# A change to a kernel

A Trainium2 kernel in raw Bass. Each change is traced through the code before it is run; then its result is given, and at the end why.

## The inputs

From the reference program:

~~~python
kernel_name = 'mk_gnn_ffn_d2_gnn_r32_17fb08'
~~~

The reference program's inputs, by name, type and shape:

~~~text
x: float32 [3125, 256]
src: int32 [50000]
dst: int32 [50000]
edge_type_64: int32 [50000]
L0_gnn_W: float32 [256, 256]
L0_gnn_a_src: float32 [8, 32]
L0_gnn_a_dst: float32 [8, 32]
L0_gnn_bias: float32 [256]
L0_ffn_Wr: float32 [256, 8]
L0_ffn_br: float32 [8]
L0_ffn_W1: float32 [8, 256, 512]
L0_ffn_b1: float32 [8, 512]
L0_ffn_W2: float32 [8, 512, 256]
L0_ffn_b2: float32 [8, 256]
L0_ffn_gamma: float32 [256]
L0_ffn_beta: float32 [256]
L1_gnn_query_emb: float32 [256]
L1_gnn_Wq: float32 [256, 256]
L1_gnn_bq: float32 [256]
L1_gnn_Wk: float32 [256, 256]
L1_gnn_bk: float32 [256]
L1_gnn_Wv: float32 [256, 256]
L1_gnn_bv: float32 [256]
L1_gnn_rel_w: float32 [64, 64]
L1_gnn_Wo: float32 [256, 256]
L1_gnn_bo: float32 [256]
L1_gnn_gamma: float32 [256]
L1_gnn_beta: float32 [256]
L1_ffn_router_w: float32 [32, 256]
L1_ffn_router_b: float32 [32]
L1_ffn_W1: float32 [32, 256, 64]
L1_ffn_b1: float32 [32, 64]
L1_ffn_W2: float32 [32, 64, 256]
L1_ffn_b2: float32 [32, 256]
~~~

## The kernel

This version passes the check below. Parts that the changes do not touch are left out, as marked.

~~~python
from contextlib import ExitStack
import numpy as np
import concourse.bass as bass
from concourse import mybir
F32 = mybir.dt.float32
BF16 = mybir.dt.bfloat16
I32 = mybir.dt.int32
U32 = mybir.dt.uint32
ALU = mybir.AluOpType
ACT = mybir.ActivationFunctionType
AX_X = mybir.AxisListType.X
P = 128
# ... lines 13 to 23 left out
BATCH = 16
STEPS = -(-(TILES + WIN - 1) // (2 * BATCH)) * 2 * BATCH
# ... lines 26 to 39 left out
class Chain:
    def __init__(self, eng, sem, count=0):
        self.eng, self.sem, self.count, self.at = eng, sem, count, None
    def enter(self, i, per, trips, first=0):
        self.entered, self.per, self.trips = self.count, per, trips
        self.at = None if isinstance(i, int) else self.count + (i * per if not first else i * per - first * per)
    def leave(self):
        assert self.count - self.entered == self.per, (self.sem, self.count - self.entered, self.per)
        if self.at is not None:
            self.count, self.at = self.entered + self.per * self.trips, None
    def value(self):
        return self.count if self.at is None else self.at + (self.count - self.entered)
# ... lines 52 to 75 left out
def allocate(ctx, nc, k):
    def dram(name, shape, dt):
        return nc.dram_tensor(name, shape, dt).ap()
    def sb(name, shape, dt=F32):
        return ctx.enter_context(nc.sbuf_tensor(name, shape, dt))
    k.dve_steps = ctx.enter_context(nc.semaphore("dve_steps"))
# ... lines 82 to 85 left out
    k.edge_rows = dram("edge_rows", [TROWS, 3 * P], I32)
# ... lines 87 to 91 left out
    k.step_win = dram("step_win", [1, STEPS], I32)
# ... lines 93 to 105 left out
    k.src_col = sb("src_col", [P, STEPS], I32)
    k.win_row = sb("win_row", [1, STEPS + BATCH], I32)
# ... lines 108 to 114 left out
def steps_of_edges(nc, k, a):
    with ExitStack() as ctx:
        def sb(name, shape, dt=F32):
            return ctx.enter_context(nc.sbuf_tensor(name, shape, dt))
        def sem(name):
            return ctx.enter_context(nc.semaphore(name))
        tiles = sb("tiles", [TP, TC, 3, P], I32)
        ends_i = sb("ends_i", [TP, 2, TC], I32)
# ... lines 123 to 133 left out
        tile_i = sb("tile_i", [SP, SC], I32)
        win_f = sb("win_f", [SP, SC])
        win_i = sb("win_i", [SP, SC], I32)
        win_x = sb("win_x", [SP, SC])
        rows = sb("rows", [SP, SC, 3, P], I32)
# ... lines 139 to 164 left out
        def _(pool):
# ... lines 166 to 213 left out
            for c4 in range(SC):
                pool.indirect_dma_start(out=rows[:, c4, :, :].rearrange("p a e -> p (a e)"), out_offset=None,
                                        in_=k.edge_rows[:, :],
                                        in_offset=bass.IndirectOffsetOnAxis(ap=tile_i[:, c4:c4 + 1], axis=0)
                                        ).then_inc(gathered, 16)
        @block.vector
        def _(v):
# ... lines 221 to 274 left out
            c.inc(v.tensor_copy(k.src_col[:, :], ps_b[:, 0:STEPS]))
# ... lines 276 to 306 left out
        def _(sp):
            for j, name in enumerate(("dst", "src", "edge_type_64")):
# ... lines 309 to 314 left out
            for j, name in enumerate(("dst", "src", "edge_type_64")):
# ... lines 316 to 357 left out
        self.before, self.turns = k.ln_rounds + turn + 1, turns
# ... lines 359 to 380 left out
def project_first(nc, k, a):
    with ExitStack() as ctx:
        def sb(name, shape, dt=F32):
            return ctx.enter_context(nc.sbuf_tensor(name, shape, dt))
        def ps(name, shape):
            return ctx.enter_context(nc.psum_tensor(name, shape, F32))
        def sem(name):
            return ctx.enter_context(nc.semaphore(name))
# ... lines 389 to 426 left out
        def _(sp):
# ... lines 428 to 433 left out
            def trip(i):
                for n, (lo, hi) in enumerate(LOTS):
                    wait(sp, h_ready, i * UNR + hi)
                    sp.dma_start(k.h_rows[bass.ds((i * UNR + lo) * P, (hi - lo) * P), :]
# ... lines 438 to 442 left out
        def _(v):
# ... lines 444 to 451 left out
            def trip(i):
                c.enter(i, Norm.LINKS, WROUNDS - 1, first=1)
# ... lines 454 to 479 left out
                act.copy(h[:, j, :], ps_h[j % 2][:, :]).then_inc(h_copied, 1)
                wait(act, h_copied, i * UNR + (j + 1))
                act.copy(ad[:, i * UNR + j, :], h[:, j, R0:RW]).then_inc(h_ready, 1)
            h_copied = sem("h0_copied")
            def trip(i):
                norm.on_scalar(act, i, k.eps)
                turn(i, 0)
                for j in range(1, UNR):
                    turn(i, j)
                    take(i, j - 1)
                take(i, UNR - 1)
            rounds(act, WROUNDS, trip)
        @block.tensor
        def _(pe):
            pe.wait_ge(loaded, all_loaded)
            for c in range(DC):
                for dc in range(DC):
                    mm = pe.transpose(ps_w[:, dc, c * P:(c + 1) * P], w[:, c, dc * P:(dc + 1) * P], k.ident[:, :])
            mm.then_inc(wt, 1)
            pe.wait_ge(abl, 4)
            for dc in range(DC):
                for c in range(DC):
                    mm = pe.matmul(ps_a[:, dc, :], w[:, c, dc * P:(dc + 1) * P],
                                   ablk[:, c, :, :].rearrange("p j h -> p (j h)"),
                                   start=(c == 0), stop=(c == DC - 1))
            mm.then_inc(wt, 1)
            pe.wait_ge(wxr, 2)
            def turn(i, j):
                wait(pe, normed, i * UNR + (j + 1))
                if j >= 2:
                    wait(pe, xt_ready, i * UNR + (j - 1))
                else:
                    wait(pe, xt_ready, i * UNR)
                for c in range(DC):
                    mm = pe.transpose(ps_t[j % 2][:, c, :], xn[:, j, c * P:(c + 1) * P], k.ident[:, :])
                mm.then_inc(turned, 1)
            def multiply(i, j):
                wait(pe, xt_ready, i * UNR + (j + 1))
                wait(pe, h_ready, i * UNR + max(j - 1, 0))
                for c in range(DC):
                    mm = pe.matmul(ps_h[j % 2][:, :], xt[:, j, c, :], wx[:, c, :], start=(c == 0), stop=(c == DC - 1))
                mm.then_inc(mm_done, 1)
            def trip(i):
                turn(i, 0)
                for j in range(1, UNR):
                    turn(i, j)
                    multiply(i, j - 1)
                multiply(i, UNR - 1)
            rounds(pe, WROUNDS, trip)
class Layer:
    def __init__(self, H, F, R, ring, messages, sums, values):
        self.H, self.F, self.R = H, F, R
        self.ring = ring
        self.messages, self.sums, self.values = messages, sums, values
        self.value_column = self.R // (2 * D) * D
        self.PH = BATCH * H
FIRST = Layer(H0, F0, R0, 3, (0, R0), (D, R0), (0, D))
SECOND = Layer(H1, F1, R1, 2, (D - H1, R1), (0, H1), (H1, H1 + D))
GROUP = 4
GROUPS = BATCH // GROUP
BATCHES = STEPS // BATCH
QP = 2
PAIRS = BATCH // QP
def edges(nc, k, L, ctx, accs):
    H, F, PH = L.H, L.F, L.PH
    first = L is FIRST
    mlo, mhi = L.messages
    MW = mhi - mlo
    hsel, hselT, mask, cuts = ((k.hsel8, k.hselT8, k.mask8, k.step_cut8) if first
                               else (k.hsel4, k.hselT4, k.mask4, k.step_cut4))
    rows_of = k.h_rows if first else k.kv_rows
    n = "e0_" if first else "e1_"
    def sb(name, shape, dt=F32):
        return ctx.enter_context(nc.sbuf_tensor(n + name, shape, dt))
    def ps(name, shape):
        return ctx.enter_context(nc.psum_tensor(n + name, shape, F32))
    def sem(name):
        return ctx.enter_context(nc.semaphore(n + name))
    R = L.ring
    two = range(2)
    ring = range(R)
    PARTS = 1 if first else 2
    g = [sb(f"rows{b}", [P, BATCH, L.R]) for b in ring]
    src_i = [sb(f"src{b}", [P, BATCH], I32) for b in ring]
    rel = [sb(f"rel{b}", [P, BATCH * P], BF16) for b in ring]
    cut = [sb(f"cut{b}", [PH, P + 4]) for b in ring]
    to_dst = [sb(f"to_dst{b}", [P, BATCH * P], BF16) for b in ring]
    HOTS = 4 if first else 2
    of_dst = [sb(f"of_dst{b}", [P, GROUP, P]) for b in range(HOTS)]
    sc = sb("scores", [P, BATCH, H])
    sc2 = sb("scores2", [P, P // H, H])
    fwd = sb("fwd", [PH, P])
    bwd = sb("bwd", [PH, P])
    diff = sb("diff", [PH, P])
    prob = sb("prob", [P, P])
    tip = sb("tip", [P, 2, BATCH])
    run = [sb(f"run{b}", [H, BATCH + 1]) for b in ring]
    join_back = sb("join_back", [H, BATCH])
    back = sb("back", [H, BATCH + 1])
    ctxt = sb("ctxt", [H, 2, BATCH])
    new_max = sb("new_max", [H, 1])
    fall = sb("fall", [H, 1])
    factor = sb("factor", [H, 1])
    diag = sb("diag", [H, H])
    node0 = sb("node0", [H, P])
# ... lines 585 to 594 stand in the diff
    ps_tip = ps_t[0:H, A:A + 2 * BATCH]
    ps_ctx = ps_t[0:PH, A + 2 * BATCH:A + 4 * BATCH]
    ps_fac = ps_t[:, A + 4 * BATCH:A + 4 * BATCH + H]
    if first:
        look = ps("look", [P, BANK])[:, 0:3 * PH].rearrange("p (s j h) -> p s j h", j=3, h=H)
    else:
        typ = [sb(f"typ{b}", [F1, BATCH * P], BF16) for b in ring]
        to_typ = sb("to_typ", [F1, BATCH * P], BF16)
        prod = [sb(f"prod{b}", [P, QP, H * F]) for b in two]
        ps_q = [ps(f"query{b}", [P, QP, D]) for b in two]
        ps_r = [ps(f"relation{b}", [P, BANK])[:, 0:QP * F].rearrange("p (s f) -> p s f", f=F) for b in two]
# ... lines 606 to 612 stand in the diff
    if not first:
        rel_copied = sem("rel_copied")
        rel_added = sem("rel_added")
        BY_POOL = (1, 3, 5, 7)
        rel_sb = sb("relations", [P, QP, F])
    look_used = sem("look_used")
    scored = sem("scored")
    sc_turned = sem("sc_turned")
    tips = sem("tips")
    tips_by_head = sem("tips_by_head")
    fall_ready = sem("fall_ready")
    factor_ready = sem("factor_ready")
    ctx_ready = sem("ctx_ready")
    ctx_back = sem("ctx_back")
    diff_ready = sem("diff_ready")
    prob_ready = sem("prob_ready")
    prob_turned = sem("prob_turned")
    prob_in_rows = sem("prob_in_rows")
    msg_ready = sem("msg_ready")
    hot_ready = sem("hot_ready")
    BY_ACT = range(2, GROUPS) if first else range(GROUPS)
    summed = sem("summed")
    added = sem("added")
    AHEAD = R * BATCH
    ROWS_IN = 16 * BATCH // PARTS
    KR = 16 if first else 32
    block = ctx.enter_context(nc.Block())
    plo = D if first else D - H
    def windows(eng, name):
        sets = []
        def load(m):
            regs = [eng.alloc_register(f"{n}{name}{len(sets)}_{s}") for s in range(BATCH)]
            sets.append(regs)
            eng.load(regs, k.win_row[0:1, bass.ds(m * BATCH, BATCH)])
            return [eng.snap(r, donate=True, min_val=0, max_val=WIN - 1) for r in regs]
        return load
    def after(i, b, d):
        return i + (b + d) // R, (b + d) % R
    def periods(eng, body, first_of, last, chain=None, per=0):
        assert first_of % R == 0
        trips = (last + 1 - first_of) // R
        with eng.Fori(0, trips) as i:
            if chain:
                chain.enter(i, per * R, trips)
            for b in ring:
                body(i + first_of // R if first_of else i, b)
            if chain:
                chain.leave()
        for m in range(first_of + trips * R, last + 1):
            body(m // R, m % R)
    @block.sync
    def _(sp):
        def load_rel(m, b):
            sp.dma_start(rel[b][:, :], k.step_rel[bass.ds(m * BATCH, BATCH), :].rearrange("s e -> (s e)")
                         .partition_broadcast(P)).then_inc(rel_in[b], 16)
# ... lines 668 to 681 stand in the diff
        periods(sp, refill, R, BATCHES - 1)
        sp.wait_ge(diff_ready, BATCHES - R + 1)
        load_rel(BATCHES, BATCHES % R)
    @block.gpsimd
# ... lines 686 to 692 stand in the diff
        pool.memset(ctxt[:, :, :], NEG).then_inc(summed, AHEAD)
# ... lines 694 to 706 stand in the diff
        def add_relations(i, b, chosen):
            keys = g[b][:, :, 0:D].rearrange("p s (h f) -> p s h f", h=H)
            for q in chosen:
                at = slice(q * QP, (q + 1) * QP)
                pool.wait_ge(rows_in[b][q * PARTS // PAIRS], (i + 1) * ROWS_IN)
                pool.wait_ge(rel_copied, (i * R + (b - 1)) * len(BY_POOL) + (BY_POOL.index(q) + 1))
                pool.tensor_tensor(keys[:, at, :, :], keys[:, at, :, :],
                                   rel_sb[:, :, :].unsqueeze(2).to_broadcast([P, QP, H, F]), ALU.add
                                   ).then_inc(rel_added, 1)
        def refill(i, b):
            if not first:
                add_relations(*after(i, b, 1), BY_POOL[:-1])
            for q in range(GROUPS):
                pool.wait_ge(summed, (i * R + b) * BATCH + ((q + 1) * GROUP + AHEAD))
                gather(i + 1, b, q)
                if q == 0 and not first:
                    add_relations(*after(i, b, 1), BY_POOL[-1:])
        for b in ring:
            for q in range(GROUPS):
                gather(0, b, q)
        periods(pool, refill, 0, BATCHES - R - 1)
        if not first:
            add_relations((BATCHES - 1) // R, (BATCHES - 1) % R, BY_POOL)
    @block.vector
    def _(v):
        c = k.chain_on(v)
        def masks(i, b):
            v.wait_ge(rel_in[b], (i + 1) * KR)
            if not first:
                v.tensor_scalar(to_typ[:, :], typ[b][:, :], k.iota_col[0:F1, 0:1], None, ALU.is_equal)
            v.tensor_scalar(to_dst[b][:, :], rel[b][:, :], k.iota_col[:, 0:1], None, ALU.is_equal
                            ).then_inc(masks_ready, 1)
        def scores_first(i, b):
            v.wait_ge(looked, i * R + (b + 1))
            v.wait_ge(rows_in[b][0], (i + 1) * ROWS_IN)
            c.link(v.tensor_reduce(sc[:, :, :], look.rearrange("p s j h -> p s h j"), AX_X, ALU.add))
            c.link(v.tensor_tensor(sc[:, :, :], sc[:, :, :], g[b][:, :, D:D + H], ALU.add))
            v.scalar_tensor_tensor(out=sc2[:, 0:BATCH, :], in0=sc[:, :, :], scalar=0.2, in1=sc[:, :, :],
                                   op0=ALU.mult, op1=ALU.max).then_inc(scored, 1)
        def scores_second(i, b, q, m=None, w=None, adds=()):
            pooled = m is not None and q in BY_POOL
            at = slice(q * QP, (q + 1) * QP)
            keys = g[b][:, at, 0:D].rearrange("p s (h f) -> p s h f", h=H)
            v.wait_ge(looked, (i * R + b) * PAIRS + (q + 1))
            v.wait_ge(rows_in[b][q * PARTS // PAIRS], (i + 1) * ROWS_IN)
            if pooled:
                add(m, adds[:1], w)
                v.wait_ge(rel_added, m * len(BY_POOL) + (BY_POOL.index(q) + 1))
            else:
                c.inc(v.tensor_tensor(keys, keys, ps_r[q % 2].unsqueeze(2).to_broadcast([P, QP, H, F]), ALU.add))
                add(m, adds[:1], w)
                c.wait()
            v.tensor_tensor(prod[q % 2][:, :, :], g[b][:, at, 0:D], ps_q[q % 2][:, :, :], ALU.mult
                            ).then_inc(look_used, 1)
            add(m, adds[1:], w)
            v.wait_ge(look_used, (i * R + b) * PAIRS + (q + 3))
            v.tensor_reduce(sc2[:, at, :], prod[q % 2][:, :, :].rearrange("p s (h f) -> p s h f", h=H), AX_X, ALU.add
                            ).then_inc(scored, 1)
        def scans(b, ini_f, ini_b):
            c.inc(v.tensor_tensor_scan(fwd[:, :], cut[b][:, 0:P], ps_t[0:PH, 0:P], ini_f, ALU.add, ALU.max))
            c.link(v.tensor_tensor_scan(bwd[:, ::-1], cut[b][:, P:0:-1], ps_t[0:PH, P - 1::-1], ini_b,
                                        ALU.add, ALU.max))
        def step_maxima(i, b):
            m = i * R + b
            v.wait_ge(sc_turned, m + 1)
            v.wait_ge(cut_in[b], (i + 1) * 16)
            c.inc(v.tensor_copy(join_back[:, :], k.joined[0:H, 2, bass.ds(m * BATCH, BATCH)]))
            scans(b, NEG, NEG)
            v.tensor_scalar(tip[0:PH, 0, :], mask[:, :], fwd[:, P - 1:P], None, ALU.mult)
            v.tensor_scalar(tip[0:PH, 1, :], mask[:, :], bwd[:, 0:1], None, ALU.mult).then_inc(tips, 1)
        def across_steps(i, b):
            m = i * R + b
            before = run[(b - 1) % R]
            v.wait_ge(tips_by_head, m + 1)
            c.inc(v.tensor_copy(run[b][:, 0:1], before[:, BATCH:BATCH + 1]))
            c.inc(v.tensor_tensor_scan(run[b][:, 1:BATCH + 1], k.joined[0:H, 1, bass.ds(m * BATCH, BATCH)],
                                       ps_tip[:, 0:BATCH], before[:, BATCH:BATCH + 1], ALU.add, ALU.max))
            c.link(v.tensor_tensor_scan(back[:, BATCH - 1::-1], join_back[:, BATCH - 1::-1],
                                        ps_tip[:, 2 * BATCH - 1:BATCH - 1:-1], NEG, ALU.add, ALU.max))
            c.inc(v.tensor_tensor(ctxt[:, 0, :], run[b][:, 0:BATCH], k.joined[0:H, 0, bass.ds(m * BATCH, BATCH)],
                                  ALU.add))
            c.link(v.tensor_tensor(ctxt[:, 1, :], back[:, 1:BATCH + 1],
                                   k.joined[0:H, 0, bass.ds(m * BATCH + 1, BATCH)], ALU.add))
            c.link(v.tensor_tensor(new_max[:, :], back[:, 0:1], ctxt[:, 0, 0:1], ALU.max))
            v.tensor_scalar(fall[:, :], ctxt[:, 0, 0:1], new_max[:, 0:1], -80.0, ALU.subtract, ALU.max
                            ).then_inc(fall_ready, 1)
            v.tensor_scalar(node0[:, :], k.iota_row[0:H, :], rel[b][0:H, 0:1], None, ALU.is_equal)
        def factors(i, b):
            v.wait_ge(factor_ready, i * R + (b + 1))
            v.scalar_tensor_tensor(out=diag[:, :], in0=k.ident[0:H, 0:H], scalar=factor[:, 0:1],
                                   in1=k.ident[0:H, 0:H], op0=ALU.mult, op1=ALU.subtract).then_inc(ctx_ready, 1)
        def differences(i, b, m=0, w=None, adds=()):
            v.wait_ge(ctx_back, i * R + (b + 1))
            c.inc(v.tensor_tensor(ini2[:, :, :], ps_ctx.rearrange("p (j s) -> p j s", j=2),
                                  mask[:, :].unsqueeze(1).to_broadcast([PH, 2, BATCH]), ALU.mult))
            add(m, adds[0:1], w)
            c.wait()
            c.inc(v.tensor_copy(fac[:, :], ps_fac))
            c.inc(v.tensor_reduce(ini[:, :], ini2[:, :, :], AX_X, ALU.add))
            add(m, adds[1:2], w)
            c.wait()
            scans(b, ini[:, 0:1], ini[:, 1:2])
            add(m, adds[2:3], w)
            c.link(v.tensor_tensor(fwd[:, :], fwd[:, :], bwd[:, :], ALU.max))
            v.tensor_tensor(diff[:, :], ps_t[0:PH, 0:P], fwd[:, :], ALU.subtract).then_inc(diff_ready, 1)
        def rescale(m, w):
            v.wait_ge(added, m * BATCH + NB)
            for acc in accs:
                sums = acc[:, w[0], L.sums[0]:L.sums[1]]
                vals = acc[:, w[0], L.values[0]:L.values[1]].rearrange("p (h f) -> p h f", h=H)
                c.inc(v.scalar_tensor_tensor(out=sums, in0=fac[:, :], scalar=1.0, in1=sums,
                                             op0=ALU.add, op1=ALU.mult))
                c.inc(v.scalar_tensor_tensor(out=vals, in0=fac[:, :].unsqueeze(2).to_broadcast([P, H, F]), scalar=1.0,
                                             in1=vals, op0=ALU.add, op1=ALU.mult))
            c.wait()
        def hot(i, b, q):
            ins = v.tensor_tensor(of_dst[q % HOTS][:, :, :], k.iota_row[:, :].unsqueeze(1).to_broadcast([P, GROUP, P]),
                                  k.rel_col[:, bass.ds((i * R + b) * BATCH + q * GROUP, GROUP)].unsqueeze(2)
                                  .to_broadcast([P, GROUP, P]), ALU.is_equal)
            if q in BY_ACT:
                ins.then_inc(hot_ready, 1)
        def values(i, b, q, half):
            if q == half == 0:
                v.wait_ge(prob_in_rows, i * R + (b + 1))
            lo = q * GROUP + half * GROUP // 2
            steps = slice(lo, lo + GROUP // 2)
            vals = g[b][:, steps, 0:D].rearrange("p s (h f) -> p s h f", h=H)
            pr = g[b][:, steps, plo:plo + H]
            ins = v.tensor_tensor(vals, vals, pr.unsqueeze(3).to_broadcast([P, GROUP // 2, H, F]), ALU.mult)
            if half:
                ins.then_inc(hot_ready, 1)
        def make(i, b, q):
            hot(i, b, q)
            if q not in BY_ACT:
                values(i, b, q, 0)
                values(i, b, q, 1)
        def add(m, steps, w):
            for s in steps:
                v.wait_ge(summed, m * BATCH + (s + 1 + AHEAD))
                v.wait_ge(added, m * BATCH + (s + NB + 1 - len(accs)))
                acc = accs[s % len(accs)]
                v.tensor_tensor(acc[:, w[s], :], acc[:, w[s], :], psm[s % NB], ALU.add).then_inc(added, 1)
        load_windows = windows(v, "dve_w")
        def period(i, b):
            m = i * R + b
            i1, b1 = after(i, b, 1)
            if first:
                scores_first(i1, b1)
                hot(i, b, 0)
                w = load_windows(m)
                rescale(m, w)
                values(i, b, 0, 0)
                values(i, b, 0, 1)
                step_maxima(i1, b1)
                make(i, b, 1)
                across_steps(i1, b1)
                add(m, [0], w)
                hot(i, b, 2)
                add(m, [1], w)
                factors(i1, b1)
                add(m, [2], w)
                hot(i, b, 3)
                add(m, [3], w)
                masks(*after(i, b, 2))
                add(m, range(4, 8), w)
                differences(i1, b1, m, w, [8, 9, 10])
                add(m, range(11, BATCH), w)
            else:
                hot(i, b, 0)
                hot(i, b, 1)
                w = load_windows(m)
                rescale(m, w)
                for q in range(PAIRS):
                    if q == 5:
                        hot(i, b, 2)
                    scores_second(i1, b1, q, m, w, range(2 * q - 6, 2 * q - 4) if q >= 3 else ())
                hot(i, b, 3)
                step_maxima(i1, b1)
                add(m, [10], w)
                across_steps(i1, b1)
                add(m, [11, 12], w)
                factors(i1, b1)
                masks(*after(i, b, 2))
                differences(i1, b1, m, w, [13, 14, 15])
        v.wait_ge(zeroed, ZEROED)
        v.wait_ge(summed, AHEAD)
        v.wait_ge(look_used, 2)
        masks(0, 0)
        for acc in accs:
            c.link(v.memset(acc[:, :, :], 0.0))
        if first:
            scores_first(0, 0)
        else:
            for q in range(PAIRS):
                scores_second(0, 0, q)
        step_maxima(0, 0)
        across_steps(0, 0)
        factors(0, 0)
        differences(0, 0)
        masks(*after(0, 0, 1))
        periods(v, period, 0, BATCHES - 2, c, 15 + 2 * len(accs) + (2 if first else PAIRS - len(BY_POOL)))
        m, i, b = BATCHES - 1, (BATCHES - 1) // R, (BATCHES - 1) % R
        w = load_windows(m)
        rescale(m, w)
        for q in range(GROUPS):
            make(i, b, q)
            if q or not first:
                lo = (q - first) * GROUP
                add(m, range(lo, lo + GROUP), w)
        if first:
            add(m, range(BATCH - GROUP, BATCH), w)
    @block.scalar
    def _(act):
        def values(i, b, q):
            for s in range(q * GROUP, (q + 1) * GROUP):
                for h in range(H):
                    lo = L.value_column + h * F
                    x = g[b][:, s, lo:lo + F]
                    ins = act.activation(x, x, ACT.Copy, scale=g[b][:, s, plo + h:plo + h + 1])
            ins.then_inc(msg_ready, 1)
        def fall_factor(m):
            act.wait_ge(fall_ready, m + 1)
            act.activation(factor[:, :], fall[:, :], ACT.Exp).then_inc(factor_ready, 1)
        def probabilities(m, b):
            act.wait_ge(diff_ready, m + 1)
            act.activation(prob[0:PH, :], diff[:, :], ACT.Exp).then_inc(prob_ready, 1)
            act.wait_ge(prob_turned, m + 1)
            act.copy(g[b][:, :, plo:plo + H],
                     ps_t[:, P:P + PH].rearrange("p (s h) -> p s h", h=H)).then_inc(prob_in_rows, 1)
        def period(i, b):
            m1, b1 = i * R + (b + 1), (b + 1) % R
            act.wait_ge(prob_in_rows, m1)
            if first:
                values(i, b, 2)
                fall_factor(m1)
                values(i, b, 3)
            else:
                for q in BY_ACT:
                    pair = BY_POOL[q]
                    act.wait_ge(looked, m1 * PAIRS + (pair + 1))
                    act.copy(rel_sb[:, :, :], ps_r[pair % 2]).then_inc(rel_copied, 1)
                    values(i, b, q)
                fall_factor(m1)
            probabilities(m1, b1)
        fall_factor(0)
        probabilities(0, 0)
        periods(act, period, 0, BATCHES - 2)
        act.wait_ge(prob_in_rows, BATCHES)
        for q in BY_ACT:
            values(0, (BATCHES - 1) % R, q)
    @block.tensor
    def _(pe):
        load_windows = windows(pe, "pe_w")
        def look_first(m, b, scores):
            w = load_windows(m)
            pe.wait_ge(masks_ready, m + 1)
            if scores:
                pe.wait_ge(scored, m)
            for s in range(BATCH):
                mm = pe.matmul(look[:, s, :, :].rearrange("p j h -> p (j h)"), to_dst[b][:, s * P:(s + 1) * P],
                               k.by_dst[:, w[s], :, :].rearrange("p j h -> p (j h)"), start=True, stop=True)
            mm.then_inc(looked, 1)
        def look_second(m, b, q, w):
            pe.wait_ge(look_used, m * PAIRS + (q + 1))
            for t in range(QP):
                s = q * QP + t
                for j in range(3):
                    pe.matmul(ps_q[q % 2][:, t, :], to_dst[b][:, s * P:(s + 1) * P],
# ... lines 975 to 984 left out
        def turn_scores(m):
            pe.wait_ge(scored, m + 1 if first else (m + 1) * PAIRS)
# ... lines 987 to 1001 left out
        def sums(m, b, steps):
            for s in steps:
                q = s // GROUP
                if s % GROUP == 0:
                    pe.wait_ge(hot_ready, m * GROUPS + (q + 1))
                    if q in BY_ACT:
                        pe.wait_ge(msg_ready, m * len(BY_ACT) + (q - BY_ACT[0] + 1))
                pe.wait_ge(added, m * BATCH + (s + 1))
                pe.matmul(psm[s % NB], of_dst[q % HOTS][:, s % GROUP, :], g[b][:, s, mlo:mhi],
                          start=True, stop=True).then_inc(summed, 1)
        def period(i, b):
            m = i * R + b
            m1, b1 = m + 1, (b + 1) % R
            if first:
# ... lines 1016 to 1039 left out
        if first:
# ... lines 1041 to 1049 left out
        if first:
# ... lines 1051 to 1055 left out
        periods(pe, period, 0, BATCHES - 2)
        pe.wait_ge(prob_in_rows, BATCHES)
        sums(BATCHES - 1, (BATCHES - 1) % R, range(BATCH))
def mix_first(nc, k, a):
    with ExitStack() as ctx:
        def sb(name, shape, dt=F32):
            return ctx.enter_context(nc.sbuf_tensor(name, shape, dt))
        def sem(name):
            return ctx.enter_context(nc.semaphore(name))
# ... lines 1065 to 1079 left out
        def _(pool):
            for r in range(WROUNDS):
                at = slice(r * UNR, (r + 1) * UNR)
                if r:
                    pool.wait_ge(merged, r)
                pool.tensor_tensor(k.acc0[:, at, :], k.acc0[:, at, :], k.acc0_odd[:, at, :], ALU.add
                                   ).then_inc(merged, 1)
        @block.vector
        def _(v):
            c = k.chain_on(v)
            v.wait_ge(loaded, all_loaded)
            def trip(i):
                c.enter(i, Norm.LINKS + 6, WROUNDS - 1, first=1)
                at = bass.ds(i * UNR, UNR)
                vals = k.acc0[:, at, 0:D].rearrange("p w (h f) -> p w h f", h=H0)
                wait(v, merged, i + 1)
                c.link(v.tensor_scalar(inv[:, :, :], k.acc0[:, at, D:R0], 1e-10, None, ALU.max))
                c.inc(v.tensor_tensor(k.x[:, at, :], k.x[:, at, :],
# ... lines 1098 to 1100 left out
                c.link(v.tensor_tensor(k.x[:, at, :], k.x[:, at, :], k.acc0[:, at, 0:D], ALU.add))
                norm.on_vector(v, c, i, lambda j: k.x[:, i * UNR + j, :])
                v.tensor_copy(k.rstd[:, at], norm.rstd[:, :])
                c.inc(v.tensor_copy(k.mean[:, at], norm.mv[:, :, 0]))
# ... lines 1105 to 1112 left out
        def _(act):
            def trip(i):
                norm.on_scalar(act, i, k.eps)
                for j in range(UNR):
                    wait(act, turned, i * UNR + (j + 1))
                    act.copy(k.xt[:, :, bass.ds((i * UNR + j) * P, P)],
# ... lines 1119 to 1135 left out
def route_first(nc, k, a):
    with ExitStack() as ctx:
        def sb(name, shape, dt=F32):
            return ctx.enter_context(nc.sbuf_tensor(name, shape, dt))
        def sem(name):
            return ctx.enter_context(nc.semaphore(name))
# ... lines 1142 to 1148 left out
        idx = sb("idx", [1, 8], I32)
# ... lines 1150 to 1222 left out
        def _(sp):
# ... lines 1224 to 1226 left out
            for e in range(TOP):
                x = sp.value_load(idx[0:1, e:e + 1], min_val=0, max_val=E0 - 1)
                one_of = bass.ds(x, 1)
# ... lines 1230 to 1239 left out
def feed_first(nc, k, a):
    with ExitStack() as ctx:
        def sb(name, shape, dt=F32):
            return ctx.enter_context(nc.sbuf_tensor(name, shape, dt))
        def sem(name):
            return ctx.enter_context(nc.semaphore(name))
# ... lines 1246 to 1282 left out
        def _(pe):
            def trip(i):
                for t in range(UP):
# ... lines 1286 to 1288 left out
                    for dc in range(DC):
                        mm = pe.matmul(ps_h[t % 4][:, 0:HALF], k.w1[:, e, dc, f * P:(f + 1) * P],
                                       k.xt[:, dc, bass.ds(i * RN + half * HALF, HALF)],
# ... lines 1292 to 1313 left out
        def _(v):
            c = k.chain_on(v)
            v.wait_ge(loaded, all_loaded)
            def trip(i):
                c.enter(i, UNR + 1 + 1 + Norm.LINKS + UNR + 3, WROUNDS - 1, first=1)
                for j in range(UNR):
                    w = i * UNR + j
                    c.inc(v.tensor_scalar(z[:, j, :], k.x[:, w, :], k.mean[:, bass.ds(w, 1)],
                                          k.rstd[:, bass.ds(w, 1)], ALU.subtract, ALU.mult))
# ... lines 1323 to 1338 left out
                at = bass.ds(i * UNR, UNR)
                c.link(v.tensor_tensor(k.x[:, at, :], k.x[:, at, :], z[:, :, :], ALU.add))
# ... lines 1341 to 1343 left out
    def sb(name, shape, dt=F32):
        return ctx.enter_context(nc.sbuf_tensor(name, shape, dt))
# ... lines 1346 to 1353 left out
def project_second(nc, k, a):
    with ExitStack() as ctx:
        def sb(name, shape, dt=F32):
            return ctx.enter_context(nc.sbuf_tensor(name, shape, dt))
        def sem(name):
            return ctx.enter_context(nc.semaphore(name))
# ... lines 1360 to 1384 left out
        def _(sp):
            def trip(i):
                for ready, dst, of, kept in ((normed, k.xin1_rows, xn, xn_kept), (kv_ready, k.kv_rows, kv, kv_kept)):
                    for n, (lo, hi) in enumerate(LOTS):
                        wait(sp, ready, i * UNR + hi)
                        sp.dma_start(dst[bass.ds((i * UNR + lo) * P, (hi - lo) * P), :]
# ... lines 1391 to 1396 left out
        def _(v):
# ... lines 1398 to 1414 left out
            def trip(i, last=0):
                c.enter(i, 0 if last else Norm.LINKS, WROUNDS - 2, first=1)
# ... lines 1417 to 1495 left out
def mix_second(nc, k, a):
    with ExitStack() as ctx:
        def sb(name, shape, dt=F32):
            return ctx.enter_context(nc.sbuf_tensor(name, shape, dt))
        def sem(name):
            return ctx.enter_context(nc.semaphore(name))
# ... lines 1502 to 1544 left out
        def _(sp):
# ... lines 1546 to 1556 left out
            load_val(slice(0, RN))
            load_xin(slice(0, RN))
            def trip(i):
                rows = bass.ds((i + 1) * RN, RN)
# ... lines 1561 to 1568 left out
        def _(v):
# ... lines 1570 to 1575 left out
            def attend(r):
                at = slice(r * UNR, (r + 1) * UNR)
                acc = k.acc1[:, at, H1:H1 + D].rearrange("p w (h f) -> p w h f", h=H1)
                c.link(v.tensor_scalar(nz[:, at, :], k.acc1[:, at, 0:H1], 0.0, None, ALU.is_equal))
                c.link(v.tensor_tensor(inv[:, :, :], nz[:, at, :], k.acc1[:, at, 0:H1], ALU.add))
                c.link(v.reciprocal(inv[:, :, :], inv[:, :, :]))
                c.link(v.tensor_tensor(acc, acc, inv[:, :, :].unsqueeze(3).to_broadcast(four), ALU.mult))
            def message(i):
                at = bass.ds(i * UNR, UNR)
                vals = val[:, :, :].rearrange("p w (h f) -> p w h f", h=H1)
                wait(v, val_in, (i + 1) * 16)
                c.link(v.tensor_tensor(vals, vals, nz[:, at, :].unsqueeze(3).to_broadcast(four), ALU.mult))
                c.inc(v.tensor_tensor(val[:, :, :], val[:, :, :], k.acc1[:, at, H1:H1 + D], ALU.add))
# ... lines 1589 to 1594 left out
            def trip(i, last=False):
                c.enter(i, 2 * Norm.LINKS + 3 + UNR + (0 if last else 2), WROUNDS - 2, first=1)
                at = bass.ds(i * UNR, UNR)
# ... lines 1598 to 1610 left out
                c.link(v.tensor_tensor(k.x[:, at, :], k.x[:, at, :], z[:, :, :], ALU.add))
                c.link(v.tensor_tensor(k.x[:, at, :], k.x[:, at, :],
# ... lines 1613 to 1657 left out
        def _(pool):
# ... lines 1659 to 1665 left out
            def trip(i, last=False):
# ... lines 1667 to 1669 left out
                pool.tensor_copy(k.xn5[:, bass.ds(i * UNR, UNR), :], y[:, :, :]).then_inc(xn_kept, 1)
# ... lines 1671 to 1674 left out
        def _(pe):
# ... lines 1676 to 1680 left out
            def turn(bank, src):
                for c in range(DC):
                    mm = pe.transpose(bank[:, c * P:(c + 1) * P], src[:, c * P:(c + 1) * P], k.ident[:, :])
# ... lines 1684 to 1719 left out
def place(nc, k, a):
    with ExitStack() as ctx:
        def sb(name, shape, dt=F32):
            return ctx.enter_context(nc.sbuf_tensor("place_" + name, shape, dt))
        def sem(name):
            return ctx.enter_context(nc.semaphore(name))
        before = sb("before", [P, P])
# ... lines 1727 to 1733 left out
        tiles_i = sb("tiles_i", [P, E1], I32)
# ... lines 1735 to 1750 left out
        def _(pool):
# ... lines 1752 to 1759 left out
            for w in range(WIN):
                pool.indirect_dma_start(out=k.sorted_rows[:, :],
                                        out_offset=bass.IndirectOffsetOnAxis(ap=k.slot_of[:, w:w + 1], axis=0),
                                        in_=k.xn5[:, w, :], in_offset=None).then_inc(scattered, 16)
# ... lines 1764 to 1823 left out
def feed_second(nc, k, a, out):
    with ExitStack() as ctx:
        def sb(name, shape, dt=F32):
            return ctx.enter_context(nc.sbuf_tensor(name, shape, dt))
        def sem(name):
            return ctx.enter_context(nc.semaphore(name))
# ... lines 1830 to 1859 left out
        def experts(eng, name):
            sets = []
            def load(i):
                regs = [eng.alloc_register(f"{name}{len(sets)}_{t}") for t in tiles]
                sets.append(regs)
                eng.load(regs, k.expert_of[0:1, bass.ds(i * FR, FR)])
# ... lines 1866 to 1868 left out
        def _(pool):
# ... lines 1870 to 1876 left out
            for w in range(WIN):
                pool.indirect_dma_start(out=back[:, w, :], out_offset=None, in_=k.y_rows[:, :],
                                        in_offset=bass.IndirectOffsetOnAxis(ap=k.slot_of[:, w:w + 1], axis=0)
                                        ).then_inc(back_in[w // LOT], 16)
        @block.sync
        def _(sp):
            def load(i, t):
                wait(sp, turned, (i - 1) * FR + (t + 1))
                sp.dma_start(rows[t][:, :], k.sorted_rows[bass.ds((i * FR + t) * P, P), :]).then_inc(rows_in[t], 16)
            def store(i, t):
                wait(sp, y_ready, i * FR + (t + 1))
                sp.dma_start(k.y_rows[bass.ds((i * FR + t) * P, P), :], y[t][:, :]).then_inc(y_kept[t], 16)
# ... lines 1889 to 1908 left out
        def _(v):
# ... lines 1910 to 1925 left out
            for r in range(WROUNDS):
                at = slice(r * UNR, (r + 1) * UNR)
                v.wait_ge(back_in[at.start // LOT], 16 * (min(WIN, (at.start // LOT + 1) * LOT) - at.start // LOT * LOT))
                v.scalar_tensor_tensor(out=k.x[:, at, :], in0=back[:, at, :], scalar=0.0, in1=k.x[:, at, :],
# ... lines 1930 to 1986 left out
def build(nc, a, out):
    k = Kernel()
    with ExitStack() as ctx:
        def sb(on, name, shape, dt=F32):
            return on.enter_context(nc.sbuf_tensor(name, shape, dt))
# ... lines 1992 to 2012 left out
        with ExitStack() as stage:
# ... lines 2014 to 2021 left out
            k.slot_of = sb(stage, "slot_of", [P, WIN], I32)
            k.expert_of = sb(stage, "expert_of", [1, SLOTS], I32)
# ... lines 2024 to 2030 left out
_INS = ['x', 'src', 'dst', 'edge_type_64', 'L0_gnn_W', 'L0_gnn_a_src', 'L0_gnn_a_dst', 'L0_gnn_bias',
# ... lines 2032 to 2050 left out
~~~

## The check

Each version is built for the chip and then run in the instruction-level simulator with its race detector on. The run must end, and the outputs must be finite and agree with the reference within bounds. A version can fail by a data race, a semaphore race, a deadlock, NaN or inf, wrong values, a read of memory that it has not written, or a refusal by the build. The simulator fills memory that was never written with NaN and refuses most reads of bytes that still belong to an earlier tile.

## Change 1, to the kernel above

~~~diff
--- before.py
+++ after.py
@@ -585,10 +585,8 @@
     ini2 = sb("ini2", [PH, 2, BATCH])
     ini = sb("ini", [PH, 2])
     fac = sb("fac", [P, H])
-    tock = sb("tock", [P, 1])
-    tick = sb("tick", [P, 1])
     NB = 6 if first else 3
-    ZEROED = 3 if first else 6
+    ZEROED = 2 if first else 5
     psm = [ps(f"sum{b}", [P, BANK])[:, 0:MW] for b in range(NB)]
     ps_t = ps("turned", [P, BANK])
     A = 2 * P
@@ -606,7 +604,7 @@
     zeroed = sem("zeroed")
     rel_in = [sem(f"rel_in{b}") for b in ring]
     cut_in = [sem(f"cut_in{b}") for b in ring]
-    src_ready = sem("src_ready")
+    src_in = [sem(f"src_in{b}") for b in ring]
     rows_in = [[sem(f"rows_in{b}_{part}") for part in range(PARTS)] for b in ring]
     masks_ready = sem("masks_ready")
     looked = sem("looked")
@@ -668,14 +666,19 @@
             if not first:
                 sp.dma_start(typ[b][:, :], k.step_typ[bass.ds(m * BATCH, BATCH), :].rearrange("s e -> (s e)")
                              .partition_broadcast(F1)).then_inc(rel_in[b], 16)
+        def load_src(m, b):
+            sp.dma_start(src_i[b][:, :], k.src_col[:, bass.ds(m * BATCH, BATCH)]).then_inc(src_in[b], 16)
         def load_cut(m, b):
             sp.dma_start(cut[b][:, :], cuts[bass.ds(m * BATCH, BATCH), :, :].rearrange("s h e -> (s h) e")
                          ).then_inc(cut_in[b], 16)
         def refill(i, b):
             m = i * R + b
             sp.wait_ge(diff_ready, m - R + 1)
+            load_src(m, b)
             load_rel(m, b)
             load_cut(m, b)
+        for b in ring:
+            load_src(b, b)
         for b in ring:
             load_rel(b, b)
             load_cut(b, b)
@@ -686,7 +689,6 @@
     def _(pool):
         pool.memset(run[R - 1][:, :], NEG).then_inc(zeroed, 1)
         pool.memset(back[:, :], NEG).then_inc(zeroed, 1)
-        pool.memset(tock[:, :], 0.0).then_inc(zeroed, 1)
         for t in () if first else (sc2, prob, tip):
             pool.memset(t[:], 0.0).then_inc(zeroed, 1)
         pool.wait_ge(zeroed, ZEROED)
@@ -694,13 +696,9 @@
         pool.memset(ini[:, :], NEG).then_inc(look_used, 2)
         pool.memset(fac[:, :], 0.0).then_inc(added, NB)
         def gather(i, b, q):
-            m = i * R + b
-            steps = slice(q * GROUP, (q + 1) * GROUP)
-            pool.tensor_copy(src_i[b][:, steps], k.src_col[:, bass.ds(m * BATCH + steps.start, GROUP)]
-                             ).then_inc(src_ready, 1)
-            pool.wait_ge(src_ready, (m * GROUPS + q) * 2 + 1)
-            pool.tensor_tensor(tick[:, :], tock[:, :], tock[:, :], ALU.add).then_inc(src_ready, 1)
-            for s in range(steps.start, steps.stop):
+            if q == 0:
+                pool.wait_ge(src_in[b], (i + 1) * 16)
+            for s in range(q * GROUP, (q + 1) * GROUP):
                 pool.indirect_dma_start(out=g[b][:, s, :], out_offset=None, in_=rows_of[:, :],
                                         in_offset=bass.IndirectOffsetOnAxis(ap=src_i[b][:, s:s + 1], axis=0)
                                         ).then_inc(rows_in[b][q * PARTS // GROUPS], 16)
~~~

### Trace

1. The hunks, in order.
   - Hunk 1 drops the SBUF tiles `tock` and `tick` and sets `ZEROED` to 2 for the first layer and 5 for the second.
   - Hunk 2 replaces the one semaphore `src_ready` by `src_in[b]`, one per ring slot (3 or 2).
   - Hunk 3 adds `load_src` on the SP queue, an SBUF to SBUF DMA from `k.src_col` to `src_i[b]`. It is called once per slot at the start and once in each `refill`.
   - Hunk 4 drops the memset of `tock`.
   - Hunk 5 removes the Pool copy, its wait and the `tick` add from `gather`, and puts one wait on `src_in[b]` at `q == 0`.

2. Does `ZEROED` still match its increments? In the first layer the increments left are `run[R - 1]` and `back`, which makes 2. In the second, `(sc2, prob, tip)` add three, which makes 5. Both `pool.wait_ge(zeroed, ZEROED)` and `v.wait_ge(zeroed, ZEROED)` read the new constant. The old 3 and 6 each counted `tock` as one more, so the two sets agree.

3. Are there leftover uses of `tick`, `tock` or `src_ready`? The printed code used them only in the removed lines. Lines 975 to 1055 of the PE stream are not printed; nothing printed lets PE depend on a Pool copy. `m` and `steps` in `gather` are gone along with all their uses there, and `s` now ranges over `range(q * GROUP, (q + 1) * GROUP)`, the same 4 steps.

4. The new operand: `src_i[b][:, :]` is [128, 16] I32, and `k.src_col[:, bass.ds(m * BATCH, BATCH)]` is [128, 16] I32. There is no cast, so an SP DMA is allowed, as the Trainium skill's DMA page ties only casts and accumulation to GpSimd. Dim 0 steps partitions and the last dim is a contiguous run of 64 bytes. The largest m is BATCHES - 1, so the slice ends at column STEPS, inside the tensor. The offset is a loop expression on the free dim, and Pool's `tensor_copy` took the same columns before, four at a time. The Trainium skill does not say how the builder lowers such an offset for an SBUF source; nothing printed forbids it.

5. Who writes `k.src_col` before SP reads it? `c.inc(v.tensor_copy(k.src_col[:, :], ps_b[:, 0:STEPS]))` in `steps_of_edges`, an earlier block. Pool read it in this block without a wait of its own, so any ordering came from the boundary between the blocks, which the printed lines do not show in full. The SP stream likewise reads `k.step_rel` and the cuts, made by earlier stages, without a local wait. The first `load_src` therefore has the same standing as its neighbours on that queue.

6. First trip, values of `src_in`. The start loop issues `load_src(b, b)` for every slot, so each `src_in[b]` rises to 16. `gather(0, b, 0)` waits for `(0 + 1) * 16` = 16. Later q of that slot are issued after that wait on the same Pool stream, and the full 16 means that all bytes have landed. Every index column is then written before its gather.

7. Middle trip, first layer, R = 3. `periods(sp, refill, R, BATCHES - 1)` begins with body index 1, so m = 3, slot 0, second load, `src_in[0]` = 32. Pool's `refill(0, 0)` calls `gather(1, 0, 0)`, which waits for `(1 + 1) * 16` = 32. At m = 7, i = 2, slot 1, the value is 48 on both sides.

8. Last trips. SP refills cover m from R to BATCHES - 1, and Pool's `refill` up to BATCHES - R - 1 gathers batches R to BATCHES - 1. The remainder after the Fori uses `body(m // R, m % R)` on both queues, so the counts match whether or not R divides BATCHES. The extra `load_rel(BATCHES, ...)` has no `load_src` and no gather behind it, so nothing waits for a load that is never issued.

9. Can the new load overwrite `src_i[b]` while the old gathers still read their offsets? The only gate is `sp.wait_ge(diff_ready, m - R + 1)`, which is `differences` of batch m - R. The old code overwrote much later, after `summed`, so the earlier point needs its own proof. In the first layer `scores_first` waits `rows_in[b][0]` for `(i + 1) * ROWS_IN`, with ROWS_IN = 16 * 16 / 1 = 256, and 16 indirect DMAs give 16 each: 256. All sixteen gathers are complete before the vector stream reaches `differences` of that batch.

10. Same question for the second layer, PARTS = 2, ROWS_IN = 128. Groups 0 and 1 feed part 0, groups 2 and 3 part 1, 8 DMAs each: 128. `scores_second` waits `rows_in[b][q * PARTS // PAIRS]` for q 0 to 7, outside the `pooled` branch, so both parts are waited for at their full count. The vector program then goes through `step_maxima`, `factors` and `differences`, whose last instruction increments `diff_ready`. Completed gathers, vector wait, `diff_ready`, SP wait: the chain is closed.

11. Could two loads of one slot share `src_in[b]` in flight and satisfy a wait early? The load for m is issued after `diff_ready` of m - R. That needs the gathers of m - R, which Pool issued after its wait for the full count of the previous load. One load per slot is in flight, and its predecessor's wait has already passed, so partial counts never mix.

12. Is there a cycle? Pool's gather of m waits for SP's load m, which waits for `differences` of m - R. That depends on gathers of m - R and older, and never on m. SP already stopped on this same wait for `load_rel`, and DMA issue ahead of it does not hold it back. The second layer's `add_relations` at `q == 0` follows the first gather as before; the new wait ahead of it is met by an older batch's work.

13. Waits that left with the block. The wait on `src_ready` guarded the Pool copy against the DMA's index read; `src_in` replaces it. The `tick` add wrote only scratch. Overwriting `g[b]` is still guarded by `pool.wait_ge(summed, ...)`, which stands before every refilling gather and is untouched.

14. Weighing: no count differs and no order is missing. The riskiest new access is the SP write of `src_i[b]` at `diff_ready`, closed by the full-count `rows_in` waits in `scores_first` and `scores_second`. What remains is the unprinted block boundary and the lowering of a loop offset on an SBUF source. The forecast is a pass.

Verdict before the run: it passes the check (chance of passing: 87 in 100).

### Result

The version failed with a data race.

~~~text
RaceCondition: Single-core race (core 0)
WRITE(e0_fac) without proper synchronization with prior op WRITE(e0_fac) which is Pool instruction #45, but this WRITE is only synchronized with Pool instructions through #44.
Prior Instruction I-834 :  PL Memset out=[dt.float32@e0_fac_set:[[8, 128], [1, 8]]] mode=Const constant=0  update:S[e0_added]+=6
Current Instruction I-1337 : DVE TensorCopy wait:S[dve_steps]>=126 out=[dt.float32@e0_fac_set:[[8, 128], [1, 8]]] in=[dt.float32@e0_turned_set+320:[[512, 128], [1, 8]]]  update:S[dve_steps]++1
~~~

## Trying a fix

The prior write is Pool's `memset` of `fac`, #45, which raises `added` by 6. The current write is `tensor_copy(fac, ps_fac)` in `differences`; its own wait, `dve_steps` >= 126, counts only vector links. The vector prologue waits for `zeroed`, `summed` and `look_used`; the last covers the `ini` memset just before, which fits #44. Its first wait on `added` is in `rescale`, after `differences(0, 0)`. Formerly Pool waited on `src_ready` for a copy issued behind the memset, then issued the gathers, whose `rows_in` the vector stream awaits. Hunk 5 removed that indirect order; `src_in` follows only SP's DMA. A repair must order #45 before the copy. `added` >= NB in the shared prologue does so directly, for `e1_` also. The other prologue memsets are already covered there.

~~~diff
--- before.py
+++ after.py
@@ -890,4 +890,5 @@
         v.wait_ge(summed, AHEAD)
         v.wait_ge(look_used, 2)
+        v.wait_ge(added, NB)
         masks(0, 0)
         for acc in accs:
~~~

Only the `fac` memset can bring `added` to NB at that point, because every other printed increment is a later vector `add`. The wait therefore covers #45 in both layers, with NB 6 and 3. Pool issues that memset before any gather, so no cycle arises, and no chain count changes. The remaining risk is another order that the removed Pool waits supplied, or the looped SBUF source offset; the printed waits appear to cover the rest. Chance of passing: 88 in 100.

The patched version stopped with an error in the simulator.

~~~text
RuntimeError: Attempt to wait on semaphore #112 x_final but uncleared and last updated by ends_reread
~~~

### A second try, on top of the first

The `fac` race is no longer reported; another fault shows that it hid. The message says that semaphore #112, allocated as `x_final`, is waited on while it still holds what `ends_reread` left. Neither name stands in a printed line, so the stages are a guess. The arithmetic is not: hunk 2 put R `src_in` semaphores where one `src_ready` stood, +2 in the first layer and +1 in the second. Likely the fresh numbers run out three sooner, and a late stage is handed an uncleared early one. The repair can give the semaphores back without sharing one across slots in flight. `cut_in[b]` serves: `load_cut` and `load_src` run for exactly the same batches behind the same gate. `rel_in[b]` does not, for `load_rel(BATCHES, ...)` has no `load_src`. Each batch then adds 32.

~~~diff
--- before.py
+++ after.py
@@ -605,5 +605,4 @@
     rel_in = [sem(f"rel_in{b}") for b in ring]
     cut_in = [sem(f"cut_in{b}") for b in ring]
-    src_in = [sem(f"src_in{b}") for b in ring]
     rows_in = [[sem(f"rows_in{b}_{part}") for part in range(PARTS)] for b in ring]
     masks_ready = sem("masks_ready")
@@ -668,5 +667,5 @@
                              .partition_broadcast(F1)).then_inc(rel_in[b], 16)
         def load_src(m, b):
-            sp.dma_start(src_i[b][:, :], k.src_col[:, bass.ds(m * BATCH, BATCH)]).then_inc(src_in[b], 16)
+            sp.dma_start(src_i[b][:, :], k.src_col[:, bass.ds(m * BATCH, BATCH)]).then_inc(cut_in[b], 16)
         def load_cut(m, b):
             sp.dma_start(cut[b][:, :], cuts[bass.ds(m * BATCH, BATCH), :, :].rearrange("s h e -> (s h) e")
@@ -698,5 +697,5 @@
         def gather(i, b, q):
             if q == 0:
-                pool.wait_ge(src_in[b], (i + 1) * 16)
+                pool.wait_ge(cut_in[b], (i + 1) * 32)
             for s in range(q * GROUP, (q + 1) * GROUP):
                 pool.indirect_dma_start(out=g[b][:, s, :], out_offset=None, in_=rows_of[:, :],
@@ -768,5 +767,5 @@
             m = i * R + b
             v.wait_ge(sc_turned, m + 1)
-            v.wait_ge(cut_in[b], (i + 1) * 16)
+            v.wait_ge(cut_in[b], (i + 1) * 32)
             c.inc(v.tensor_copy(join_back[:, :], k.joined[0:H, 2, bass.ds(m * BATCH, BATCH)]))
             scans(b, NEG, NEG)
~~~

Each layer now holds one semaphore fewer than the passing kernel. Both loads of a slot must land before either wait passes at 32 per batch, and the next pair follows `diff_ready`, behind the vector wait and, through the gathers, Pool's. No load waits for its own batch, so no cycle arises. The risks are a left-out use of `cut_in` and a clearing scheme that depends on exact numbers rather than on the total. Chance of passing: 82 in 100.

The patched version passed the check.

The pass shows that `added` >= NB together with the removal of the five `src_in` semaphores, three in the first layer and two in the second, suffices; it does not show that giving back fewer would. The patched version was not run on a chip. The patch cures the race. The semaphore shortage remains a guess at left-out lines, and no run tested the `cut_in` hunks apart from the wait. The patch adds one order that the change did not need: the gathers of a batch also await its cut load. `step_maxima` already followed the index load, because the scores before it wait for `rows_in`. The wait could also stand directly before `differences(0, 0)`.

## Why change 1 failed

A DMA issued after a Pool instruction does not show that the instruction has completed: the Trainium skill's GPSIMD page says that completion does not hold back the next Pool instruction. Before the change, Pool's wait on its own later copy supplied that completion ahead of the gathers.

The second fault has its own rule: a semaphore taken over while it still holds an earlier owner's count must be cleared before anything uses it under the new name, or the wait meets that leftover count. That the extra semaphores brought this about is likely, as the allocation is not printed.

On a chip the printed code makes either result harmless. `rescale(0)` waits for `added` at `NB`, then multiplies accumulators zeroed by `v.memset(acc[:, :, :], 0.0)`; any finite `fac` leaves zero. Later writes of `fac` follow that wait. Only the checker objects (chip not run).

The trace in hindsight. Step 13 went wrong. It says "The wait on `src_ready` guarded the Pool copy against the DMA's index read; `src_in` replaces it" and took that to be the wait's only effect. The first `src_in` loads wait for nothing, so they carry nothing about Pool.

No step took the Pool prologue in order: the memsets raising `zeroed`, then `ctxt` raising `summed`, then `ini` raising `look_used`, then `fac` raising `added`. Matching each with the vector prologue's three waits shows that `added` is missing before `differences(0, 0)`. Step 2 checked the count of `zeroed` but left these neighbours alone.

Step 14's "no order is missing" is therefore false. Step 3 is wrong in a detail: between lines 975 and 1055 the PE stream is only partly left out, for `sums` and the start of `turn_scores` and `period` are printed. The arithmetic of steps 6, 7, 9 and 10 recounts correctly, and the index-buffer chain they follow is not what the first message names.

Step 1 gave the number of new semaphores per layer, 3 or 2, but no step asked what the larger total does to the later stages. The patched version holds fewer than the kernel before the change.

To carry over. When a change removes a compute instruction and the wait on it ahead of a DMA, list every earlier access on that engine whose completion reached other engines through that DMA's semaphore. Check that each is still ordered, by a wait of its own or through another chain, before the other engine makes a conflicting access to the same bytes. When a change adds semaphores, count them over the whole kernel, and see whether one that an existing wait already uses can serve.
